# A change to a kernel

A Trainium2 kernel in Tile for eight cores. Each change is traced through the code before it is run; then its result is given, and at the end why.

## The inputs

From the reference program:

~~~python
kernel_name = 'mk_seq_postln_d1_jaxref_r2_810fc7'
_drawn_inputs = setup_float32
def setup_float32(seed: int=0):
    np.random.seed(seed)
    _w = jnp.asarray
    def _L0_attn_setup():
        import jax, jax.numpy as jnp
        import numpy as np
        NUM_HEADS = 16
        key = jax.random.key(0)
        kx, kq, kk, kv = jax.random.split(key, 4)
        N, S, D = (2, 2048, 512)
        scale = 1.0 / np.sqrt(D)
        x = jax.random.normal(kx, (N, S, D), dtype=jnp.float32)
        Wq = jax.random.normal(kq, (D, D), dtype=jnp.float32) * scale
        Wk = jax.random.normal(kk, (D, D), dtype=jnp.float32) * scale
        Wv = jax.random.normal(kv, (D, D), dtype=jnp.float32) * scale
        return {'x': x, 'Wq': Wq, 'Wk': Wk, 'Wv': Wv}
    _L0_attn_in = _L0_attn_setup()
    def _L0_ffn_setup():
        import jax, jax.numpy as jnp
        import numpy as np
        MAX_VAL = 100.0
        key = jax.random.key(0)
        k1, k2, k3 = jax.random.split(key, 3)
        B, S, D_IN, D_OUT = (4, 4096, 512, 512)
        x = jax.random.normal(k1, (B, S, D_IN), dtype=jnp.float32)
        weights = jax.random.normal(k2, (D_OUT, D_IN), dtype=jnp.float32)
        scale = jnp.ones((D_OUT,), dtype=jnp.float32)
        bias = jax.random.normal(k3, (D_OUT,), dtype=jnp.float32)
        return {'x': x, 'weights': weights, 'scale': scale, 'bias': bias}
    _L0_ffn_in = _L0_ffn_setup()
    _d = {'L0_attn_x': _L0_attn_in['x'], 'L0_attn_Wq': _L0_attn_in['Wq'], 'L0_attn_Wk': _L0_attn_in['Wk'], 'L0_attn_Wv': _L0_attn_in['Wv'], 'L0_ffn_weights': _L0_ffn_in['weights'], 'L0_ffn_scale': _L0_ffn_in['scale'], 'L0_ffn_bias': _L0_ffn_in['bias']}
    _x0 = _d['L0_attn_x']
    _d['L0_attn_x'] = jax.random.normal(jax.random.fold_in(jax.random.key(0), 1), (4, 2048, 512), dtype=_x0.dtype)
    del _x0
    return _d
def setup_float32(seed=0):
    import zlib
    import numpy as np
    out = dict(_drawn_inputs(seed))
    spreads = {'L0_ffn_scale': (1.0, 0.2)}
    factors = {}
    for name, (base, spread) in spreads.items():
        noise = np.random.default_rng([zlib.crc32(name.encode()), seed]).standard_normal(out[name].shape)
        drawn = base * np.exp(spread * noise) if base else spread * noise
        out[name] = jnp.asarray(drawn.astype(out[name].dtype))
    for name, factor in factors.items():
        out[name] = (out[name] * factor).astype(out[name].dtype)
    return out
def setup_inputs():
    return {k: jnp.asarray(v).astype(jnp.bfloat16) for k, v in setup_float32(0).items()}
~~~

## The kernel

This version passes the check below.

~~~python
from concourse import mybir, bass
N_CORES = 8
BLOCKS = [(0, 0, 512), (0, 512, 512), (1, 0, 512), (1, 512, 512), (2, 0, 512), (2, 512, 512),
          (3, 0, 512), (3, 512, 256), (3, 768, 256)]
RING = 32
def input_shard_spec():
    return {}
def kernel(tc, ins, outs):
    nc = tc.nc
    bf = mybir.dt.bfloat16
    f32 = mybir.dt.float32
    ACT = mybir.ActivationFunctionType
    ALU = mybir.AluOpType
    ET = mybir.EngineType
    PSUM = bass.MemoryType.PSUM
    x = ins["L0_attn_x"]
    Wq, Wk, Wv = ins["L0_attn_Wq"], ins["L0_attn_Wk"], ins["L0_attn_Wv"]
    Wf, fs, fb = ins["L0_ffn_weights"], ins["L0_ffn_scale"], ins["L0_ffn_bias"]
    out = outs[0]
    out_rows = out[:, :, :].rearrange("n s d -> (n s) d").rearrange("(r t p) d -> t p r d", r=8, p=128)
    scale = 1.0 / (32.0 ** 0.5)
    xf = x[:, :, :].rearrange("n s d -> (n s) d")
    pid = nc.sync.partition_id()
    own = nc.sync.snap(pid * 1024)
    oth = nc.sync.snap((pid // 2) * 2048 + ((pid + 1) % 2) * 1024)
    import contextlib
    with contextlib.ExitStack() as es:
        const = es.enter_context(tc.tile_pool(name="const", bufs=1))
        work = es.enter_context(tc.tile_pool(name="work", bufs=3))
        psS = es.enter_context(tc.tile_pool(name="psS", bufs=1, space=PSUM))
        psO = es.enter_context(tc.tile_pool(name="psO", bufs=1, space=PSUM))
        Wqk = const.tile([128, 8, 512], bf, name="Wqk")
        WqT, WkT = Wqk[:, 0:4, :], Wqk[:, 4:8, :]
        WvT = const.tile([128, 4, 512], bf, name="WvT")
        WfT = const.tile([128, 4, 512], bf, name="WfT")
        xTs = [const.tile([128, 8, 512], bf, name=f"xT{j}") for j in range(2)]
        xT = [xTs[j // 2][:, 4 * (j % 2):4 * (j % 2) + 4, :] for j in range(4)]
        KT = const.tile([128, 4, 2048], bf, name="KT")
        QT = const.tile([128, 4, 1024], bf, name="QT")
        V = const.tile([128, 16, 512], bf, name="V")
        ring = const.tile([128, RING, 512], bf, name="ring")
        xr = const.tile([128, 8, 512], bf, name="xr")
        w0 = [ring[:, 24 + i, :] for i in range(3)]
        scb = const.tile([128, 512], bf, name="scb")
        brow = const.tile([128, 512], bf, name="brow")
        orow = const.tile([128, 128], bf, name="orow")
        ident = const.tile([128, 128], bf, name="ident")
        sel = const.tile([128, 4], bf, name="sel")
        ones = const.tile([128, 32], bf, name="ones")
        mhalf = const.tile([128, 4], f32, name="mhalf")
        nc.scalar.preload_act_table_set("natural_log_exp_and_others")
        nc.sync.dma_start(out=w0[0], in_=Wk[0:128, :])
        nc.sync.dma_start(out=w0[1], in_=Wq[0:128, :])
        nc.sync.dma_start(out=xr[:, 0:4, :], in_=xf[bass.ds(own, 512), :].rearrange("(t p) d -> p t d", p=128))
        nc.sync.dma_start(out=w0[2], in_=Wv[0:128, :])
        def load_wT(dst, src, r0, r1):
            for c in range(4):
                nc.sync.dma_start_transpose(dst[:, c, r0:r1], src[r0:r1, c * 128:(c + 1) * 128])
        def load_xT(ck):
            base = own if ck < 2 else oth
            for c in range(4):
                nc.sync.dma_start_transpose(xT[ck][:, c, :],
                                            xf[bass.ds(base + (ck % 2) * 512, 512), c * 128:(c + 1) * 128])
        load_xT(1)
        load_xT(2)
        load_xT(3)
        load_wT(WqT, Wq, 128, 512)
        load_wT(WkT, Wk, 128, 512)
        load_wT(WvT, Wv, 128, 512)
        load_wT(WfT, Wf, 0, 512)
        nc.sync.dma_start(out=xr[:, 4:8, :], in_=xf[bass.ds(own + 512, 512), :].rearrange("(t p) d -> p t d", p=128))
        warm = const.tile([128, 256], bf, name="warm")
        nc.vector.memset(warm[:], 0.0)
        nc.gpsimd.memset(ident[:], 0.0)
        nc.gpsimd.affine_select(out=ident[:], in_=ident[:], compare_op=ALU.not_equal, fill=1.0,
                                base=0, pattern=[[-1, 128]], channel_multiplier=1)
        nc.vector.memset(ones[:], 1.0)
        nc.vector.memset(mhalf[:], -0.5)
        nc.gpsimd.memset(sel[:], 0.0)
        nc.gpsimd.affine_select(out=sel[:], in_=sel[:], compare_op=ALU.not_equal, fill=1.0,
                                base=0, pattern=[[-32, 4]], channel_multiplier=1)
        nc.vector.memset(brow[:], 0.0)
        nc.vector.memset(orow[:], 0.0)
        nc.vector.memset(orow[0:1, :], 1.0)
        nc.gpsimd.dma_start(out=brow[0:1, :], in_=fb[:].rearrange("(a d) -> a d", a=1))
        nc.gpsimd.dma_start(out=scb[:], in_=fs[:].rearrange("(a d) -> a d", a=1).to_broadcast([128, 512]))
        def misc(shape=(128, 512)):
            return psO.tile(list(shape), f32, name="misc", tag="misc")
        def proj_K(g, ck, ps=None):
            p = ps if ps is not None else misc()
            for c in range(4):
                nc.tensor.matmul(p[:, :], lhsT=WkT[:, c, g * 128:(g + 1) * 128], rhs=xT[ck][:, c, :],
                                 start=(c == 0), stop=(c == 3))
            nc.vector.tensor_copy(KT[:, g, ck * 512:(ck + 1) * 512], p[:, :])
        def proj_Q(g, j, act=False, ps=None):
            p = ps if ps is not None else misc()
            for c in range(4):
                nc.tensor.matmul(p[:, :], lhsT=WqT[:, c, g * 128:(g + 1) * 128], rhs=xT[j][:, c, :],
                                 start=(c == 0), stop=(c == 3))
            if act:
                nc.scalar.copy(QT[:, g, j * 512:(j + 1) * 512], p[:, :])
            else:
                nc.vector.tensor_copy(QT[:, g, j * 512:(j + 1) * 512], p[:, :])
        def proj_V(g, ck):
            p = misc((128, 4, 128))
            for i in range(4):
                for c in range(4):
                    nc.tensor.matmul(p[:, i, :], lhsT=xT[ck][:, c, i * 128:(i + 1) * 128],
                                     rhs=WvT[:, c, g * 128:(g + 1) * 128],
                                     start=(c == 0), stop=(c == 3), skip_group_check=True)
            nc.vector.tensor_copy(V[:, ck * 4:(ck + 1) * 4, g * 128:(g + 1) * 128], p[:])
        def prep_ffn(c):
            t = work.tile([128, 512], bf, name="wsgn", tag="wsgn")
            nc.vector.tensor_scalar(t[:], WfT[:, c, :], scalar1=0.0, scalar2=2.0, op0=ALU.is_ge, op1=ALU.mult)
            nc.vector.scalar_tensor_tensor(WfT[:, c, :], t[:], -1.0, scb[:], op0=ALU.add, op1=ALU.mult)
        units = []
        ustart = []
        for bi, (g, q0, qn) in enumerate(BLOCKS):
            m = 512 // qn
            ustart.append(len(units))
            for kg in range(16 // m):
                for h in range(4):
                    units.append((bi, g, kg, h, q0, qn, m))
        ustart.append(len(units))
        n_units = len(units)
        chunks = []
        s = 0
        sz = 3
        while s < n_units:
            e = min(s + sz, n_units)
            chunks.append((s, e))
            s = e
            sz = 5 - sz
        S_tiles = {}
        pvt = {}
        def emit_S(ci):
            s, e = chunks[ci]
            big = ci % 2 == 0
            t = psS.tile([128, 3 if big else 2, 512], f32, name="SA" if big else "SB", tag="SA" if big else "SB")
            S_tiles[ci] = t
            mm = max(units[u][6] for u in range(s, e))
            for k in range(mm):
                for u in range(s, e):
                    bi, g, kg, h, q0, qn, m = units[u]
                    if k >= m:
                        continue
                    kt = kg * m + k
                    nc.tensor.matmul(t[:, u - s, k * qn:(k + 1) * qn],
                                     lhsT=KT[32 * h:32 * h + 32, g, kt * 128:(kt + 1) * 128],
                                     rhs=QT[32 * h:32 * h + 32, g, q0:q0 + qn],
                                     start=True, stop=True, skip_group_check=True)
        def emit_exp(ci):
            s, e = chunks[ci]
            t = S_tiles.pop(ci)
            a = s
            while a < e:
                b = min(e, (a // RING + 1) * RING)
                nc.scalar.activation(ring[:, a % RING:a % RING + (b - a), :], t[:, a - s:b - s, :], ACT.Exp, scale=scale)
                a = b
        def emit_PV(s, e):
            for u in range(s, e):
                bi, g, kg, h, q0, qn, m = units[u]
                if kg == 0 and h == 0:
                    pvt[bi] = (psO.tile([128, 512], f32, name="pv", tag="pv"),
                                    psO.tile([128, 512], f32, name="sm", tag="sm"))
            mm = max(units[u][6] for u in range(s, e))
            for k in range(mm):
                for u in range(s, e):
                    bi, g, kg, h, q0, qn, m = units[u]
                    if k >= m:
                        continue
                    kt = kg * m + k
                    pv = pvt[bi][0]
                    nc.tensor.matmul(pv[32 * h:32 * h + 32, 0:qn],
                                     lhsT=V[:, kt, g * 128 + h * 32:g * 128 + h * 32 + 32],
                                     rhs=ring[:, u % RING, k * qn:(k + 1) * qn],
                                     start=(kt == 0), stop=(kt == 15), skip_group_check=True)
        def emit_add(o):
            bi, g, kg, h, q0, qn, m = units[o * 8]
            r0 = (o * 8) % RING
            pa = work.tile([128, 2048], bf, name="pa", tag="pa", bufs=2)
            if m == 1:
                nc.vector.tensor_tensor(pa[:].rearrange("p (a b) -> p a b", a=4), ring[:, r0:r0 + 4, :],
                                        ring[:, r0 + 4:r0 + 8, :], op=ALU.add)
            else:
                nc.vector.tensor_tensor(pa[:].rearrange("p (a b) -> p a b", a=8), ring[:, r0:r0 + 8, 0:256],
                                        ring[:, r0:r0 + 8, 256:512], op=ALU.add)
            return pa
        def emit_sum(o, pa):
            bi, g, kg, h, q0, qn, m = units[o * 8]
            sm = pvt[bi][1]
            n_o = (16 // m) * 4 // 8
            oo = o - ustart[bi] // 8
            if m == 1:
                todo = [[pa[:, hh * 512:(hh + 1) * 512] for hh in range(4)]]
            else:
                parts = 256 // qn
                todo = []
                for a in range(2):
                    for k in range(parts):
                        todo.append([pa[:, (a * 4 + hh) * 256 + k * qn:(a * 4 + hh) * 256 + (k + 1) * qn] for hh in range(4)])
            for i, row in enumerate(todo):
                for hh in range(4):
                    nc.tensor.matmul(sm[32 * hh:32 * hh + 32, 0:qn], lhsT=ones[:], rhs=row[hh],
                                     start=(oo == 0 and i == 0), stop=(oo == n_o - 1 and i == len(todo) - 1),
                                     skip_group_check=True)
        def group_evac(bi, g, q0, qn, act=False):
            pv, sm = pvt.pop(bi)
            aT = work.tile([128, 512], bf, name="aT", tag="aT", bufs=2)
            sT = work.tile([128, 512], bf, name="sT", tag="sT", bufs=2)
            nc.vector.tensor_copy(sT[:, 0:qn], sm[:, 0:qn])
            if act:
                nc.scalar.copy(aT[:, 0:qn], pv[:, 0:qn])
            else:
                nc.vector.tensor_copy(aT[:, 0:qn], pv[:, 0:qn])
            return aT, sT
        def group_rows(bi, g, q0, qn, aT, sT, alloc=misc):
            nt = qn // 128
            p = alloc((128, 4, 4))
            for t in range(nt):
                nc.tensor.matmul(p[:, t, :], lhsT=sT[:, t * 128:(t + 1) * 128], rhs=sel[:], start=True, stop=True,
                                 skip_group_check=True)
            rc = work.tile([128, 4, 4], f32, name="rc", tag="rc")
            nc.vector.reciprocal(rc[:, 0:nt, :], p[:, 0:nt, :])
            return rc
        def group_rows2(bi, g, q0, qn, aT, rc, alloc=misc):
            nt = qn // 128
            p = alloc((128, 4, 128))
            for t in range(nt):
                nc.tensor.matmul(p[:, t, :], lhsT=aT[:, t * 128:(t + 1) * 128], rhs=ident[:], start=True, stop=True,
                                 skip_group_check=True)
            t0 = q0 // 128
            an = work.tile([128, 4, 128], f32, name="an", tag="an", bufs=2)
            nc.vector.tensor_tensor(an[:, 0:nt, :].rearrange("p t (h e) -> p t h e", h=4),
                                    p[:, 0:nt, :].rearrange("p t (h e) -> p t h e", h=4),
                                    rc[:, 0:nt, :].unsqueeze(3).to_broadcast([128, nt, 4, 32]), op=ALU.mult)
            eng = nc.vector if g == 3 else nc.gpsimd
            eng.tensor_tensor(out=xr[:, t0:t0 + nt, g * 128:(g + 1) * 128], in0=an[:, 0:nt, :],
                              in1=xr[:, t0:t0 + nt, g * 128:(g + 1) * 128], op=ALU.add)
        def ln_stats(src, tag):
            nt = len(src)
            mv = work.tile([128, 4, 2], f32, name="mv" + tag, tag="mv" + tag)
            for t in range(nt):
                st = work.tile([128, 6], f32, name="st", tag="st")
                nc.vector.bn_stats(st[:], src[t])
                nc.vector.bn_aggr(mv[:, t, :], st[:])
            rs = work.tile([128, 4], f32, name="rs" + tag, tag="rs" + tag)
            nc.gpsimd.tensor_scalar(rs[:, 0:nt], mv[:, 0:nt, 1], scalar1=1e-5, scalar2=None, op0=ALU.add)
            nc.gpsimd.tensor_tensor(out=rs[:, 0:nt], in0=rs[:, 0:nt], in1=mhalf[:, 0:nt], op=ALU.pow)
            return mv, rs
        def ln_apply(dst, src, mv, rs, t):
            nc.vector.tensor_scalar(dst, src, scalar1=mv[:, t, 0:1], scalar2=rs[:, t:t + 1],
                                    op0=ALU.subtract, op1=ALU.mult)
        evs = [xTs[0], xTs[1], Wqk] + [const.tile([128, 8, 512], bf, name=f"ev{t}") for t in range(5)]
        evs = [evs[3], evs[4], evs[5], evs[6], evs[7], evs[0], evs[1], evs[2]]
        hb = {}
        hT = {}
        h2 = {}
        l1 = {}
        l2 = {}
        def ln1_stats(t):
            l1[t] = ln_stats([xr[:, t, :]], "a")
        def ln1_apply(t):
            hb[t] = work.tile([128, 512], bf, name="hb", tag="hb", bufs=4)
            ln_apply(hb[t][:], xr[:, t, :], *l1.pop(t), 0)
        def h_tr(t, alloc=misc, act=False):
            p = alloc((128, 4, 128))
            for c in range(4):
                nc.tensor.matmul(p[:, c, :], lhsT=hb[t][:, c * 128:(c + 1) * 128], rhs=ident[:], start=True, stop=True,
                                 skip_group_check=True)
            hT[t] = work.tile([128, 4, 128], bf, name="hT", tag="hT", bufs=2)
            if act:
                nc.scalar.copy(hT[t][:], p[:, :, :])
            else:
                nc.vector.tensor_copy(hT[t][:], p[:, :, :])
        def ffn(t, alloc=misc):
            p = alloc((128, 512))
            for c in range(4):
                nc.tensor.matmul(p[:, :], lhsT=hT[t][:, c, :], rhs=WfT[:, c, :], start=(c == 0), stop=False)
            nc.tensor.matmul(p[:, :], lhsT=orow[:], rhs=brow[:], start=False, stop=True)
            y = work.tile([128, 512], f32, name="y", tag="y", bufs=2)
            nc.vector.tensor_scalar(y[:], p[:, :], scalar1=100.0, scalar2=-100.0, op0=ALU.min, op1=ALU.max)
            h2[t] = work.tile([128, 512], f32, name="h2", tag="h2", bufs=3)
            nc.vector.tensor_tensor(out=h2[t][:], in0=y[:], in1=hb[t][:], op=ALU.add)
            l2[t] = ln_stats([h2[t][:]], "b")
        ccs = {}
        def open_cc():
            cm = tc.collective(replica_groups=[list(range(8))], shared_outs=[e[:] for e in evs], sems=8)
            ccs["cc"] = es.enter_context(cm)
        def send(t):
            cc = ccs["cc"]
            fo = work.tile([128, 512], bf, name="fo", tag="fo", bufs=3)
            ln_apply(fo[:], h2[t][:], *l2.pop(t), 0)
            inc = cc.remote_dma_broadcast_einops(evs[t][:], fo[:], remote_sem=cc.sems[t], repeat="R p f -> S p R f")
            cc.wait_inc(cc.sems[t], inc, acquire=[evs[t][:]])
            nc.sync.dma_start(out=out_rows[t], in_=evs[t][:])
        fill = []
        def at(it, fn):
            fill.append((it, len(fill), fn))
        def run_fill(it, n=100):
            fill.sort(key=lambda z: (z[0], z[1]))
            while fill and n and fill[0][0] <= it:
                fill.pop(0)[2]()
                n -= 1
        def bank(i):
            if i < 3:
                return psS.tile([128, 3, 512], f32, name="SA", tag="SA")
            return psS.tile([128, 2, 512], f32, name="SB", tag="SB")
        with tc.manual_schedule(engines={ET.PE, ET.Activation, ET.DVE}):
            def po(tag):
                return psO.tile([128, 512], f32, name=tag, tag=tag)
            wm = po("misc")
            for i in range(22):
                nc.tensor.matmul(wm[:, 0:256], lhsT=warm[:, 0:128], rhs=warm[:, 0:256], start=True, stop=True,
                                 skip_group_check=True)
            def tr4(ps, srcs):
                for i, sr in enumerate(srcs):
                    nc.tensor.matmul(ps[:, i * 128:(i + 1) * 128], lhsT=sr, rhs=ident[:],
                                     start=True, stop=True, skip_group_check=True)
            def as4(ps):
                return ps.rearrange("p (c d) -> p c d", c=4)
            p = po("pv")
            tr4(p, [w0[0][:, c * 128:(c + 1) * 128] for c in range(4)])
            nc.vector.tensor_copy(WkT[:, :, 0:128], as4(p[:]))
            p = po("sm")
            tr4(p, [w0[1][:, c * 128:(c + 1) * 128] for c in range(4)])
            nc.scalar.copy(WqT[:, :, 0:128], as4(p[:]))
            spots = [bank(0)[:, 0, :], bank(3)[:, 0, :], po("misc"), po("pv")]
            for c in range(4):
                tr4(spots[c], [xr[:, t, c * 128:(c + 1) * 128] for t in range(4)])
                if c % 2 == 0:
                    nc.vector.tensor_copy(xT[0][:, c, :], spots[c][:, :])
                else:
                    nc.scalar.copy(xT[0][:, c, :], spots[c][:, :])
            proj_K(0, 0, ps=po("sm"))
            proj_Q(0, 0, act=True, ps=bank(3)[:, 0, :])
            def wv0():
                m0 = misc()
                tr4(m0, [w0[2][:, c * 128:(c + 1) * 128] for c in range(4)])
                nc.vector.tensor_copy(WvT[:, :, 0:128], as4(m0[:]))
            at(0, wv0)
            at(0, lambda: proj_V(0, 0))
            for i, fn in enumerate([lambda: proj_K(0, 1), lambda: proj_V(0, 1), lambda: proj_K(0, 2),
                                    lambda: proj_V(0, 2), lambda: proj_K(0, 3), lambda: proj_V(0, 3),
                                    lambda: proj_Q(0, 1)]):
                at([1, 3, 4, 6, 7, 9, 11][i], fn)
            for g in range(1, 4):
                b = int(ustart[2 * g] / 5)
                at(b - 6, lambda g=g: proj_Q(g, 0))
                at(b - 4, lambda g=g: proj_K(g, 0))
                at(b - 2, lambda g=g: proj_V(g, 0))
                at(b + 0, lambda g=g: proj_K(g, 1))
                at(b + 2, lambda g=g: proj_V(g, 1))
                at(b + 4, lambda g=g: proj_K(g, 2))
                at(b + 5, lambda g=g: proj_V(g, 2))
                at(b + 7, lambda g=g: proj_K(g, 3))
                at(b + 9, lambda g=g: proj_V(g, 3))
                at(b + 11, lambda g=g: proj_Q(g, 1))
            for c in range(4):
                at(40 + 2 * c, lambda c=c: prep_ffn(c))
            at(92, open_cc)
            def tail(st):
                run_fill(10 ** 9)
                g, q0, qn = BLOCKS[-1]
                cnt = [0]
                def alloc(shape):
                    cnt[0] += 1
                    tg = ["pv", "sm", "misc", "SA", "SB"][cnt[0] % 5]
                    if tg == "SA":
                        p = bank(0)[:, 0, :]
                    elif tg == "SB":
                        p = bank(3)[:, 0, :]
                    else:
                        p = po(tg)
                    if len(shape) == 3:
                        n = shape[1] * shape[2]
                        return p[:, 0:n].rearrange("p (a b) -> p a b", a=shape[1])
                    return p
                rc = group_rows(0, g, q0, qn, st["a"], st["s"], alloc)
                group_rows2(0, g, q0, qn, st["a"], rc, alloc)
                ts = list(range(q0 // 128, (q0 + qn) // 128))
                for fn in (ln1_stats, ln1_apply, lambda t: h_tr(t, alloc, True), lambda t: ffn(t, alloc), send):
                    for t in ts:
                        fn(t)
            n_it = (len(chunks) + 1) // 2
            next_pv = 0
            gi = 0
            pas = []
            it = 0
            while gi < len(BLOCKS) or fill:
                if 2 * it < len(chunks):
                    emit_S(2 * it)
                    emit_exp(2 * it)
                run_fill(it)
                if 2 * it + 1 < len(chunks):
                    emit_S(2 * it + 1)
                    emit_exp(2 * it + 1)
                if it > 0 and gi < len(BLOCKS):
                    for o in pas:
                        emit_sum(*o)
                    pas = []
                    if next_pv == ustart[gi + 1]:
                        g, q0, qn = BLOCKS[gi]
                        st = {}
                        st["a"], st["s"] = group_evac(gi, g, q0, qn, act=gi == len(BLOCKS) - 1)
                        def r1(bi=gi, g=g, q0=q0, qn=qn, st=st):
                            st["r"] = group_rows(bi, g, q0, qn, st["a"], st["s"])
                        def r2(bi=gi, g=g, q0=q0, qn=qn, st=st):
                            group_rows2(bi, g, q0, qn, st["a"], st["r"])
                        if gi == len(BLOCKS) - 1:
                            gi += 1
                            tail(st)
                            break
                        at(it + 1, r1)
                        at(it + 2, r2)
                        if g == 3:
                            t0, nt = q0 // 128, qn // 128
                            for t in range(nt):
                                b = it + 2 + 2 * t
                                at(b, lambda t=t0 + t: ln1_stats(t))
                                at(b + 1, lambda t=t0 + t: ln1_apply(t))
                                at(b + 2, lambda t=t0 + t: h_tr(t))
                                at(b + 3, lambda t=t0 + t: ffn(t))
                                at(b + 4, lambda t=t0 + t: send(t))
                        gi += 1
                    else:
                        avail = chunks[min(2 * it - 1, len(chunks) - 1)][1]
                        e = min(avail // 4 * 4, ustart[gi + 1])
                        if e > next_pv:
                            emit_PV(next_pv, e)
                        for o in range(next_pv // 8, e // 8):
                            pas.append((o, emit_add(o)))
                        next_pv = e
                it += 1
~~~

## The check

Each version is built for the chip and then run in the instruction-level simulator with its race detector on. The run must end, and the outputs must be finite and agree with the reference within bounds. A version can fail by a data race, a semaphore race, a deadlock, NaN or inf, wrong values, a read of memory that it has not written, or a refusal by the build. The simulator fills memory that was never written with NaN and refuses most reads of bytes that still belong to an earlier tile. Tile gives a tile its slot at its first write; tiles of one tag take their slots in the order in which the code first writes them, while other ready work may be reordered; a deadlock over slots is found when the kernel is built.

## Change 1, to the kernel above

~~~diff
--- before.py
+++ after.py
@@ -1,7 +1,7 @@
 from concourse import mybir, bass
 N_CORES = 8
-BLOCKS = [(0, 0, 512), (0, 512, 512), (1, 0, 512), (1, 512, 512), (2, 0, 512), (2, 512, 512),
-          (3, 0, 512), (3, 512, 256), (3, 768, 256)]
+BLOCKS = [(0, 0, 512), (0, 512, 512), (1, 0, 512), (1, 512, 512), (2, 0, 512), (3, 0, 512),
+          (2, 512, 512), (3, 512, 256), (3, 768, 256)]
 RING = 32
 def input_shard_spec():
     return {}
@@ -86,12 +86,18 @@
         nc.gpsimd.dma_start(out=scb[:], in_=fs[:].rearrange("(a d) -> a d", a=1).to_broadcast([128, 512]))
         def misc(shape=(128, 512)):
             return psO.tile(list(shape), f32, name="misc", tag="misc")
+        late = []
+        def later(fn):
+            late.append(fn)
+        def run_late():
+            while late:
+                late.pop(0)()
         def proj_K(g, ck, ps=None):
             p = ps if ps is not None else misc()
             for c in range(4):
                 nc.tensor.matmul(p[:, :], lhsT=WkT[:, c, g * 128:(g + 1) * 128], rhs=xT[ck][:, c, :],
                                  start=(c == 0), stop=(c == 3))
-            nc.vector.tensor_copy(KT[:, g, ck * 512:(ck + 1) * 512], p[:, :])
+            later(lambda: nc.vector.tensor_copy(KT[:, g, ck * 512:(ck + 1) * 512], p[:, :]))
         def proj_Q(g, j, act=False, ps=None):
             p = ps if ps is not None else misc()
             for c in range(4):
@@ -100,7 +106,7 @@
             if act:
                 nc.scalar.copy(QT[:, g, j * 512:(j + 1) * 512], p[:, :])
             else:
-                nc.vector.tensor_copy(QT[:, g, j * 512:(j + 1) * 512], p[:, :])
+                later(lambda: nc.vector.tensor_copy(QT[:, g, j * 512:(j + 1) * 512], p[:, :]))
         def proj_V(g, ck):
             p = misc((128, 4, 128))
             for i in range(4):
@@ -108,7 +114,7 @@
                     nc.tensor.matmul(p[:, i, :], lhsT=xT[ck][:, c, i * 128:(i + 1) * 128],
                                      rhs=WvT[:, c, g * 128:(g + 1) * 128],
                                      start=(c == 0), stop=(c == 3), skip_group_check=True)
-            nc.vector.tensor_copy(V[:, ck * 4:(ck + 1) * 4, g * 128:(g + 1) * 128], p[:])
+            later(lambda: nc.vector.tensor_copy(V[:, ck * 4:(ck + 1) * 4, g * 128:(g + 1) * 128], p[:]))
         def prep_ffn(c):
             t = work.tile([128, 512], bf, name="wsgn", tag="wsgn")
             nc.vector.tensor_scalar(t[:], WfT[:, c, :], scalar1=0.0, scalar2=2.0, op0=ALU.is_ge, op1=ALU.mult)
@@ -221,7 +227,7 @@
                 nc.tensor.matmul(p[:, t, :], lhsT=sT[:, t * 128:(t + 1) * 128], rhs=sel[:], start=True, stop=True,
                                  skip_group_check=True)
             rc = work.tile([128, 4, 4], f32, name="rc", tag="rc")
-            nc.vector.reciprocal(rc[:, 0:nt, :], p[:, 0:nt, :])
+            later(lambda: nc.vector.reciprocal(rc[:, 0:nt, :], p[:, 0:nt, :]))
             return rc
         def group_rows2(bi, g, q0, qn, aT, rc, alloc=misc):
             nt = qn // 128
@@ -230,13 +236,15 @@
                 nc.tensor.matmul(p[:, t, :], lhsT=aT[:, t * 128:(t + 1) * 128], rhs=ident[:], start=True, stop=True,
                                  skip_group_check=True)
             t0 = q0 // 128
-            an = work.tile([128, 4, 128], f32, name="an", tag="an", bufs=2)
-            nc.vector.tensor_tensor(an[:, 0:nt, :].rearrange("p t (h e) -> p t h e", h=4),
-                                    p[:, 0:nt, :].rearrange("p t (h e) -> p t h e", h=4),
-                                    rc[:, 0:nt, :].unsqueeze(3).to_broadcast([128, nt, 4, 32]), op=ALU.mult)
-            eng = nc.vector if g == 3 else nc.gpsimd
-            eng.tensor_tensor(out=xr[:, t0:t0 + nt, g * 128:(g + 1) * 128], in0=an[:, 0:nt, :],
-                              in1=xr[:, t0:t0 + nt, g * 128:(g + 1) * 128], op=ALU.add)
+            def fin():
+                an = work.tile([128, 4, 128], f32, name="an", tag="an", bufs=2)
+                nc.vector.tensor_tensor(an[:, 0:nt, :].rearrange("p t (h e) -> p t h e", h=4),
+                                        p[:, 0:nt, :].rearrange("p t (h e) -> p t h e", h=4),
+                                        rc[:, 0:nt, :].unsqueeze(3).to_broadcast([128, nt, 4, 32]), op=ALU.mult)
+                eng = nc.vector if bi == len(BLOCKS) - 1 else nc.gpsimd
+                eng.tensor_tensor(out=xr[:, t0:t0 + nt, g * 128:(g + 1) * 128], in0=an[:, 0:nt, :],
+                                  in1=xr[:, t0:t0 + nt, g * 128:(g + 1) * 128], op=ALU.add)
+            later(fin)
         def ln_stats(src, tag):
             nt = len(src)
             mv = work.tile([128, 4, 2], f32, name="mv" + tag, tag="mv" + tag)
@@ -248,8 +256,8 @@
             nc.gpsimd.tensor_scalar(rs[:, 0:nt], mv[:, 0:nt, 1], scalar1=1e-5, scalar2=None, op0=ALU.add)
             nc.gpsimd.tensor_tensor(out=rs[:, 0:nt], in0=rs[:, 0:nt], in1=mhalf[:, 0:nt], op=ALU.pow)
             return mv, rs
-        def ln_apply(dst, src, mv, rs, t):
-            nc.vector.tensor_scalar(dst, src, scalar1=mv[:, t, 0:1], scalar2=rs[:, t:t + 1],
+        def ln_apply(dst, src, mv, rs, t, eng):
+            eng.tensor_scalar(dst, src, scalar1=mv[:, t, 0:1], scalar2=rs[:, t:t + 1],
                                     op0=ALU.subtract, op1=ALU.mult)
         evs = [xTs[0], xTs[1], Wqk] + [const.tile([128, 8, 512], bf, name=f"ev{t}") for t in range(5)]
         evs = [evs[3], evs[4], evs[5], evs[6], evs[7], evs[0], evs[1], evs[2]]
@@ -260,9 +268,9 @@
         l2 = {}
         def ln1_stats(t):
             l1[t] = ln_stats([xr[:, t, :]], "a")
-        def ln1_apply(t):
+        def ln1_apply(t, eng):
             hb[t] = work.tile([128, 512], bf, name="hb", tag="hb", bufs=4)
-            ln_apply(hb[t][:], xr[:, t, :], *l1.pop(t), 0)
+            ln_apply(hb[t][:], xr[:, t, :], *l1.pop(t), 0, eng)
         def h_tr(t, alloc=misc, act=False):
             p = alloc((128, 4, 128))
             for c in range(4):
@@ -272,25 +280,28 @@
             if act:
                 nc.scalar.copy(hT[t][:], p[:, :, :])
             else:
-                nc.vector.tensor_copy(hT[t][:], p[:, :, :])
-        def ffn(t, alloc=misc):
+                later(lambda: nc.vector.tensor_copy(hT[t][:], p[:, :, :]))
+        def ffn(t, alloc=misc, eng=None):
             p = alloc((128, 512))
             for c in range(4):
                 nc.tensor.matmul(p[:, :], lhsT=hT[t][:, c, :], rhs=WfT[:, c, :], start=(c == 0), stop=False)
             nc.tensor.matmul(p[:, :], lhsT=orow[:], rhs=brow[:], start=False, stop=True)
-            y = work.tile([128, 512], f32, name="y", tag="y", bufs=2)
-            nc.vector.tensor_scalar(y[:], p[:, :], scalar1=100.0, scalar2=-100.0, op0=ALU.min, op1=ALU.max)
-            h2[t] = work.tile([128, 512], f32, name="h2", tag="h2", bufs=3)
-            nc.vector.tensor_tensor(out=h2[t][:], in0=y[:], in1=hb[t][:], op=ALU.add)
+            def fin():
+                y = work.tile([128, 512], f32, name="y", tag="y", bufs=2)
+                nc.vector.tensor_scalar(y[:], p[:, :], scalar1=100.0, scalar2=-100.0, op0=ALU.min, op1=ALU.max)
+                h2[t] = work.tile([128, 512], f32, name="h2", tag="h2", bufs=3)
+                (eng or nc.gpsimd).tensor_tensor(out=h2[t][:], in0=y[:], in1=hb[t][:], op=ALU.add)
+            later(fin)
+        def ln2_stats(t):
             l2[t] = ln_stats([h2[t][:]], "b")
         ccs = {}
         def open_cc():
             cm = tc.collective(replica_groups=[list(range(8))], shared_outs=[e[:] for e in evs], sems=8)
             ccs["cc"] = es.enter_context(cm)
-        def send(t):
+        def send(t, eng):
             cc = ccs["cc"]
             fo = work.tile([128, 512], bf, name="fo", tag="fo", bufs=3)
-            ln_apply(fo[:], h2[t][:], *l2.pop(t), 0)
+            ln_apply(fo[:], h2[t][:], *l2.pop(t), 0, eng)
             inc = cc.remote_dma_broadcast_einops(evs[t][:], fo[:], remote_sem=cc.sems[t], repeat="R p f -> S p R f")
             cc.wait_inc(cc.sems[t], inc, acquire=[evs[t][:]])
             nc.sync.dma_start(out=out_rows[t], in_=evs[t][:])
@@ -333,6 +344,7 @@
                 else:
                     nc.scalar.copy(xT[0][:, c, :], spots[c][:, :])
             proj_K(0, 0, ps=po("sm"))
+            run_late()
             proj_Q(0, 0, act=True, ps=bank(3)[:, 0, :])
             def wv0():
                 m0 = misc()
@@ -344,23 +356,28 @@
                                     lambda: proj_V(0, 2), lambda: proj_K(0, 3), lambda: proj_V(0, 3),
                                     lambda: proj_Q(0, 1)]):
                 at([1, 3, 4, 6, 7, 9, 11][i], fn)
+            first = {1: 2, 2: 4, 3: 5}
+            second = {1: 3, 2: 6, 3: 7}
+            order = []
             for g in range(1, 4):
-                b = int(ustart[2 * g] / 5)
-                at(b - 6, lambda g=g: proj_Q(g, 0))
-                at(b - 4, lambda g=g: proj_K(g, 0))
-                at(b - 2, lambda g=g: proj_V(g, 0))
-                at(b + 0, lambda g=g: proj_K(g, 1))
-                at(b + 2, lambda g=g: proj_V(g, 1))
-                at(b + 4, lambda g=g: proj_K(g, 2))
-                at(b + 5, lambda g=g: proj_V(g, 2))
-                at(b + 7, lambda g=g: proj_K(g, 3))
-                at(b + 9, lambda g=g: proj_V(g, 3))
-                at(b + 11, lambda g=g: proj_Q(g, 1))
-            for c in range(4):
-                at(40 + 2 * c, lambda c=c: prep_ffn(c))
-            at(92, open_cc)
+                u0 = ustart[first[g]]
+                order.append((u0 / 5 - 3, lambda g=g: proj_Q(g, 0)))
+                order.append((ustart[second[g]] / 5 - 3, lambda g=g: proj_Q(g, 1)))
+                for ck in range(4):
+                    order.append(((u0 + 16 * ck) / 5 - 2.5, lambda g=g, ck=ck: proj_K(g, ck)))
+                    order.append(((u0 + 16 * ck) / 5 - 1.5, lambda g=g, ck=ck: proj_V(g, ck)))
+            order.sort(key=lambda z: z[0])
+            slot = 10.0 ** 9
+            for dl, fn in reversed(order):
+                slot = min(slot - 1.5, dl)
+                at(int(slot), fn)
+            for c in range(4):
+                at(66 + 2 * c, lambda c=c: later(lambda: prep_ffn(c)))
+            at(78, open_cc)
             def tail(st):
-                run_fill(10 ** 9)
+                while fill:
+                    run_fill(fill[0][0])
+                    run_late()
                 g, q0, qn = BLOCKS[-1]
                 cnt = [0]
                 def alloc(shape):
@@ -376,12 +393,17 @@
                         n = shape[1] * shape[2]
                         return p[:, 0:n].rearrange("p (a b) -> p a b", a=shape[1])
                     return p
-                rc = group_rows(0, g, q0, qn, st["a"], st["s"], alloc)
-                group_rows2(0, g, q0, qn, st["a"], rc, alloc)
+                bi = len(BLOCKS) - 1
+                rc = group_rows(bi, g, q0, qn, st["a"], st["s"], alloc)
+                run_late()
+                group_rows2(bi, g, q0, qn, st["a"], rc, alloc)
+                run_late()
                 ts = list(range(q0 // 128, (q0 + qn) // 128))
-                for fn in (ln1_stats, ln1_apply, lambda t: h_tr(t, alloc, True), lambda t: ffn(t, alloc), send):
+                for fn in (ln1_stats, lambda t: ln1_apply(t, nc.vector), lambda t: h_tr(t, alloc, True),
+                           lambda t: ffn(t, alloc, nc.vector), ln2_stats, lambda t: send(t, nc.vector)):
                     for t in ts:
                         fn(t)
+                        run_late()
             n_it = (len(chunks) + 1) // 2
             next_pv = 0
             gi = 0
@@ -415,13 +437,13 @@
                         at(it + 2, r2)
                         if g == 3:
                             t0, nt = q0 // 128, qn // 128
+                            step = 4 if nt == 4 else 1
                             for t in range(nt):
-                                b = it + 2 + 2 * t
-                                at(b, lambda t=t0 + t: ln1_stats(t))
-                                at(b + 1, lambda t=t0 + t: ln1_apply(t))
+                                b = it + 3 + step * t
+                                at(b, lambda t=t0 + t: later(lambda: (ln1_stats(t), ln1_apply(t, nc.gpsimd))))
                                 at(b + 2, lambda t=t0 + t: h_tr(t))
                                 at(b + 3, lambda t=t0 + t: ffn(t))
-                                at(b + 4, lambda t=t0 + t: send(t))
+                                at(b + 4, lambda t=t0 + t: later(lambda: (ln2_stats(t), send(t, nc.gpsimd))))
                         gi += 1
                     else:
                         avail = chunks[min(2 * it - 1, len(chunks) - 1)][1]
@@ -431,4 +453,5 @@
                         for o in range(next_pv // 8, e // 8):
                             pas.append((o, emit_add(o)))
                         next_pv = e
+                run_late()
                 it += 1
~~~

### Trace

1. The diff, hunk by hunk.
- `BLOCKS`: entries 5 and 6 swap, so (3,0,512) precedes (2,512,512).
- `late`, `later`, `run_late`: a list of deferred closures.
- `proj_K`, `proj_Q`, `proj_V`: the DVE copy out of the `misc` bank is deferred.
- `group_rows`, `group_rows2`: reciprocal, normalise and residual add are deferred. The add moves to GpSimd except in the last block.
- `ln_apply`, `ln1_apply`, `send`: take an engine. `h_tr`, `ffn`: evacuation deferred, with `ln2_stats` split off.
- Prologue: a `run_late()` after `proj_K(0, 0)`.
- Projection schedule: deadlines spaced by 1.5. `prep_ffn` moves to 66–72, and `open_cc` from 92 to 78.
- `tail`: drains with `run_late`.
- g==3 chain: starts at `it + 3`, step 4 or 1.
- Loop end: `run_late()`.

2. Unit table. Seven blocks of 64 units, then two of 32, give `ustart` 0, 64, 128, 192, 256, 320, 384, 448, 480, 512. Iteration `it` emits S for units 5·it to 5·it+4. There are 205 chunks, the last being 510–511 at it 102.

3. Are K, Q and V copied before their readers in code order? For head group 0, `proj_K(0,1)` at it 1 is copied at the end of it 1; unit 16 is scored at it 3. `proj_V(0,1)` is copied at the end of it 3; PV reaches unit 16 at it 4, where `avail` is 20. `proj_Q(0,1)` at 11 precedes unit 64 at it 12. These close.

4. The reversed deadline loop by hand.
- g=3: Q1 at 86, V3 72, K3 70, V2 68, K2 67, V1 65, K1 64, V0 62, K0 61, Q0 59.
- g=2: Q1 73, V3 58, K3 56, V2 55, K2 53, V1 52, K1 50, V0 49, K0 47, Q0 46.
- g=1: Q1 35, V3 33, K3 32, V2 30, K2 29, V1 27, K1 25, V0 24, K0 22, Q0 21.

Unit 128 is scored at it 25, unit 384 at 76 and unit 448 at 89. Each copy lands earlier, so nothing unwritten is read.

5. Can `misc`, with one slot, deadlock now that its reader comes late? A second `misc` in one iteration makes PE wait for the late DVE copy. DVE first runs that iteration's `emit_add` or `group_evac`. `emit_add` reads exps emitted an iteration earlier. Its `pa` slot was freed by a sum emitted an iteration earlier, because at most one octet is added per iteration: 128→140 at it 28 adds only octet 16. So two users at it 29 (K2 and r2), 55, 67, 92 and 103 only stall.

6. `group_evac` is the dangerous case: it waits for `emit_sum` matmuls queued behind the fills. Evacuations fall at 14, 27, 40, 53, 65, 78, 91, 97 and 104. The `misc` users there are: none, V(1,1), none, K(2,2), V(3,1), none, h_tr(2), none, ffn(5). One each, and the previous user is already copied. The cycle does not form.

7. The FFN chain. Block 5 evacuates at 78, with r1 at 79 and r2 at 80; token tile 0 runs ln1 at 81, h_tr at 83, ffn at 84 and send at 85. Tile 3 sends at 97. `prep_ffn` ends at 72. Block 7 evacuates at 97; tiles 4 and 5 send at 104 and 105. Tail takes over at 104: its late list is send(4), fin of ffn(5), then send(5), so `h2[5]` exists before its stats.

8. GpSimd operands. `an`, `xr`, `y`, `hb`, `mv` and `rs` are all SBUF. PSUM reads (`p` in both `fin` closures) stay on `nc.vector`. The Trainium skill's PSUM page bars GpSimd from PSUM; no moved operation breaks that.

9. `open_cc` at 78. Its line is `shared_outs=[e[:] for e in evs]`, and the reordered `evs` puts `xTs[0]` at 5, `xTs[1]` at 6 and `Wqk` at 7. Who still reads these after it 78? Step 4 puts `proj_Q(3, 1)` at 86: `lhsT=WqT[:, c, ...]` reads `Wqk[:, 0:4]`, and `rhs=xT[j][:, c, :]` with j=1 reads `xTs[0][:, 4:8]`. Before the change, g=3 had b = int(384/5) = 76 and Q1 at 87, ahead of opening at 92. Now the reads come eight iterations after the buffers were handed to the peers.

10. Does something else hold a peer back until that read ends? Peers write `evs[5]` in send(5) and `evs[7]` in send(7), at their own it 104 or in tail. On one core, Q(3,1) must finish before its own block 7, but that orders the core's own sends only. A peer's send(5) needs its `fo`, its `h2` and the openness of the collective. The readiness given at 78 cannot cover a matmul traced at 86.

11. Could `cc.wait_inc(cc.sems[t], inc, ...)` for an earlier tile order it? A peer's wait on `sems[3]` needs this core's send(3) at 97, which follows Q(3,1) on PE: the skill's TensorE page says matmuls complete in program order. But that wait guards `evs[3]` and the output DMA. No printed line makes `fo`, `ln_apply` or the broadcast of tile 5 depend on it. The queue that carries wait and broadcast is not printed. On the printed lines, a core two dozen iterations ahead can write `xTs[0]` while a slower core's PE still streams it. For `Wqk` the same holds with send(7).

12. Other new accesses: `hb` has four slots, `h2` three, `fo` three, `hT` two, and each is consumed within a few iterations. The residual add on GpSimd and the later `bn_stats` on DVE share `xr` within one core, where Tile sets the waits.

13. Weighing. Deferred copies precede their readers, and the slot cycles of steps 5 and 6 do not close. What stays open is step 9: local reads of `xTs[0]` and `Wqk` after these became remote write targets, with no visible edge from Q(3,1) to a peer's send(5) or send(7). Timing would usually keep them apart, but a detector judges order, not distance. The forecast is a data race on those buffers; a pass would need an ordering hidden in the collective's waits.

Verdict before the run: it fails with a data race (chance of passing: 17 in 100).

### Result

The version failed with a data race.

~~~text
concourse.bass_interp.WorkerRaceCondition: Worker process crashed during simulation: 1 (exit code 1), 2 (exit code 1), 3 (exit code 1), 4 (exit code 1), 5 (exit code 1), 6 (exit code 1), 7 (exit code 1), 8 (exit code 1)
Worker 1 raised bass_rust.RaceCondition: Multi-core race on xT0_111: prior op issued by core 0, current op issued by core 7 (detected on core 0)
WRITE(xT0_111) without proper synchronization with prior op READ(xT0_111) which is core 0 PE instruction #3048, but this WRITE is only synchronized with core 0 PE instructions through #2684.
Prior Instruction I-2394 :  PE Matmult out=[dt.float32@misc_2390_set:[[512, 128], [1, 512]]] in=[dt.bfloat16@xT0_111_set+3584:[[4096, 128], [1, 512]], dt.bfloat16@Wqk_108_set+1920:[[4096, 128], [1, 128]]] start_tensor_calc=False stop_tensor_calc=True tile_size=(128, 128) tile_position=(0, 0) ldweights=False  update:S[PE_88]+=4 layer=timed_kernel
Current Instruction I-3077 :  PL RemoteDMABroadcastHostgenTriggerAnt out=[dt.bfloat16@xT0_111_set:[[4096, 128], [1, 4096]]] in=[dt.bfloat16@fo_3075_set:[[512, 128], [1, 512]]] contiguous_bytes=1024 remote_sem=106 remote_sem_name=collective_5_88 local_sem_update=SyncUpdate(sync_type='semaphore', id=131, ant_name='DMAHOSTGEN2_88', update_mode='sem-add-imm', update_value=16, update_reg=None) src_stride_d=0 src_stride_i=262144 src_stride_j=0 dst_stride_s=1024 dst_stride_i=262144 dst_stride_j=0 dim_i=128 dim_j=1 dst_shared=False cce=0 cce_dtype=0 replica_group_size=8 port_peer_only=False  layer=tim [cut]
Prior Instruction Traceback:
File "kernel.py", line 416, in kernel
run_fill(it)
File "kernel.py", line 314, in run_fill
fill.pop(0)[2]()
File "kernel.py", line 365, in <lambda>
order.append((ustart[second[g]] / 5 - 3, lambda g=g: proj_Q(g, 1)))
File "kernel.py", line 104, in proj_Q
nc.tensor.matmul(p[:, :], lhsT=WqT[:, c, g * 128:(g + 1) * 128], rhs=xT[j][:, c, :],
Current Instruction Tr
~~~

## Trying a fix

Step 9 found this. In I-2394, `xT0` +3584 and `Wqk` +1920 are the c = 3 operands of `proj_Q(3, 1)`, core 0 PE #3048; core 7's I-3077, semaphore `collective_5_88`, is ordered only through #2684. A repair can put that projection before `open_cc`, which also covers `Wqk`.

~~~diff
--- before.py
+++ after.py
@@ -363,5 +363,5 @@
                 u0 = ustart[first[g]]
                 order.append((u0 / 5 - 3, lambda g=g: proj_Q(g, 0)))
-                order.append((ustart[second[g]] / 5 - 3, lambda g=g: proj_Q(g, 1)))
+                order.append((min(ustart[second[g]] / 5 - 3, 76), lambda g=g: proj_Q(g, 1)))
                 for ck in range(4):
                     order.append(((u0 + 16 * ck) / 5 - 2.5, lambda g=g, ck=ck: proj_K(g, ck)))
~~~

`proj_Q(3, 1)` moves from iteration 86 to 76, before `open_cc` at 78. The other slots stay: `proj_Q(2, 1)` keeps 73.8, below 74.5. Iteration 76 has no other `misc` user and no evacuation, and the `QT` columns written are first read at 89, so neither a slot cycle nor an overwrite arises. The remaining risk is a second race in the collective or the moved Pool work, which the first report could have hidden; a pass is likely. Chance of passing: 85 in 100.

The patched version passed the check.

The run confirms that tracing `proj_Q(3, 1)` before `open_cc` removes the reported race and that no other fault stops the check; the patched version was not run on a chip. It cures the fault, adding no wait of its own. It gives up the late deadline: the projection comes ten iterations sooner. Opening after 86 would serve too, if the first send, at 85, were delayed behind it. No hunk is proven alone.

## Why change 1 failed

The rule comes from the code and the run: a local read of the old contents of a buffer in `shared_outs` must be traced before `open_cc`, unless something else orders the peers' writes after it; here nothing does. `cc.wait_inc` by default executes nothing and holds no engine, so earlier tiles' waits do not hold a peer's `send(5)`. Before the change, the projection at 87 preceded the opening at 92.

On a chip the gap of 18 iterations should keep read and write apart; harm is not run.

The trace in hindsight. Step 9 decided it, and step 10 named the right writer.

Step 11 overstates the distance in "two dozen iterations ahead": `send(5)` is issued in the tail entered at iteration 104, and 104 - 86 = 18.

Step 11 also rested on an unprinted queue. The message shows the broadcast on PL, and the rule on `cc.wait_inc` above closes the doubt. The suspicion about `Wqk` and `send(7)` stems from the same late read; the patched version removes it too. The slot cycles of steps 5 and 6 did not appear at build time.

To carry over. When a change moves the opening of a collective or reschedules work around it, list every local read of the old contents of buffers in its `shared_outs` and check that each is traced before the opening, or that something else orders the peer's write after it. Reads of what the peers sent, such as the output DMA of `send`, come later and are ordered by `acquire=` instead.
